# Token inversion rewritten around exponent/mantissa-coded bf16 tokens, with the routing schedule on the Vector and Tensor engines moved to match

A Trainium2 kernel in raw Bass, reviewed for correctness before it was run.

## The reference

~~~python
import numpy as np
import jax
import jax.numpy as jnp
def _softmax(x, axis=-1):
    return jax.nn.softmax(x, axis=axis)
def _gelu(x):
    return jax.nn.gelu(x, approximate=True)
def _silu(x):
    return jax.nn.silu(x)
def _sigmoid(x):
    return jax.nn.sigmoid(x)
def _layernorm(x, axis=-1, eps=1e-05):
    m = jnp.mean(x, axis=axis, keepdims=True)
    v = jnp.var(x, axis=axis, keepdims=True)
    return (x - m) / jnp.sqrt(v + eps)
def _scatter_add(tgt, idx, src, axis=0):
    return tgt.at[idx].add(src)
def _segment_sum(src, seg, n):
    return jax.ops.segment_sum(src, seg, n)
kernel_name = 'mk_cond_resid_d1_seqx_r2_3a38c0'
def setup_inputs(seed: int=0):
    np.random.seed(seed)
    _w = jnp.asarray
    def _rec_inputs():
        import jax
        import jax.numpy as jnp
        _rk = jax.random.key(seed)
        x = -0.0003929 + 0.9999 * jax.random.normal(jax.random.fold_in(_rk, 1), (8, 1024, 512), jnp.float32)
        _lenS = 1024 - jax.random.randint(jax.random.fold_in(_rk, 7), (8,), 0, max(1, 1024 // 4) + 1, jnp.int32)
        _lenS2 = 1024 - jax.random.randint(jax.random.fold_in(_rk, 8), (8,), 0, max(1, 1024 // 4) + 1, jnp.int32)
        itok_BxS_2_50255 = jax.random.randint(jax.random.fold_in(_rk, 11), (8, 1024), 2, 25128, jnp.int32)
        cond_1024 = -0.00920427 + 1.00102 * jax.random.normal(jax.random.fold_in(_rk, 12), (8, 512), jnp.float32)
        return (x, itok_BxS_2_50255, cond_1024)
    x, itok_BxS_2_50255, cond_1024 = _rec_inputs()
    def _L0_cond_setup():
        import jax, jax.numpy as jnp
        import numpy as np
        HASH_PRIME = 5099
        MIN_CAPACITY = 4
        key = jax.random.key(seed)
        ks = jax.random.split(key, 8)
        B, T, D, F, E = (8, 1024, 512, 1024, 16)
        return {'x': jax.random.normal(ks[0], (B, T, D), dtype=jnp.float32), 'token_ids': jax.random.randint(ks[1], (B, T), 0, 50257, dtype=jnp.int32), 'shift_state': jax.random.normal(ks[2], (B, D), dtype=jnp.float32), 'time_maa_k': jax.random.uniform(ks[3], (D,), dtype=jnp.float32), 'time_maa_r': jax.random.uniform(ks[4], (D,), dtype=jnp.float32), 'w_recept': jax.random.normal(ks[5], (D, D), dtype=jnp.float32) * 0.02, 'w_key': jax.random.normal(ks[6], (E, D, F), dtype=jnp.float32) * 0.02, 'w_value': jax.random.normal(ks[7], (E, F, D), dtype=jnp.float32) * 0.02}
    _L0_cond_all = _L0_cond_setup()
    _L0_cond_in = {k: v for k, v in _L0_cond_all.items() if k in ('time_maa_k', 'time_maa_r', 'w_recept', 'w_key', 'w_value')}
    del _L0_cond_all
    return {'x': x, 'itok_BxS_2_50255': itok_BxS_2_50255, 'cond_1024': cond_1024, 'L0_cond_time_maa_k': _L0_cond_in['time_maa_k'], 'L0_cond_time_maa_r': _L0_cond_in['time_maa_r'], 'L0_cond_w_recept': _L0_cond_in['w_recept'], 'L0_cond_w_key': _L0_cond_in['w_key'], 'L0_cond_w_value': _L0_cond_in['w_value']}
def reference(x, itok_BxS_2_50255, cond_1024, L0_cond_time_maa_k, L0_cond_time_maa_r, L0_cond_w_recept, L0_cond_w_key, L0_cond_w_value):
    import jax
    import jax.numpy as jnp
    def _L0_cond_ref(x, token_ids, shift_state, time_maa_k, time_maa_r, w_recept, w_key, w_value):
        import jax, jax.numpy as jnp
        import numpy as np
        HASH_PRIME = 5099
        MIN_CAPACITY = 4
        B, T, D = x.shape
        E = w_key.shape[0]
        N = B * T
        C = max(MIN_CAPACITY, N // E)
        xprev = jnp.concatenate([shift_state[:, None, :], x[:, :-1]], axis=1)
        dxprev = xprev - x
        xk = x + dxprev * time_maa_k
        xr = x + dxprev * time_maa_r
        e_idx = token_ids.reshape(N).astype(jnp.int32) * HASH_PRIME % E
        onehot = (e_idx[:, None] == jnp.arange(E, dtype=jnp.int32)[None, :]).astype(jnp.int32)
        pos = jnp.take_along_axis(jnp.cumsum(onehot, axis=0), e_idx[:, None], axis=1)[:, 0] - 1
        keep = pos < C
        slot = jnp.where(keep, e_idx * C + pos, E * C)
        xk_flat = xk.reshape(N, D)
        buf = jnp.zeros((E * C + 1, D), dtype=x.dtype).at[slot].set(xk_flat)
        expert_in = buf[:E * C].reshape(E, C, D)
        h = jnp.square(jax.nn.relu(jnp.einsum('ecd,edf->ecf', expert_in, w_key)))
        expert_out = jnp.einsum('ecf,efd->ecd', h, w_value)
        out_pad = jnp.concatenate([expert_out.reshape(E * C, D), jnp.zeros((1, D), dtype=x.dtype)], axis=0)
        y = out_pad[slot].reshape(B, T, D)
        r = jax.nn.sigmoid(jnp.einsum('btd,ed->bte', xr, w_recept))
        return r * y
    x = x + _L0_cond_ref(x, itok_BxS_2_50255, cond_1024, L0_cond_time_maa_k, L0_cond_time_maa_r, L0_cond_w_recept, L0_cond_w_key, L0_cond_w_value)
    return x
_drawn_inputs = setup_inputs
def setup_inputs(seed=0):
    import zlib
    import numpy as np
    out = dict(_drawn_inputs(seed))
    spreads = {}
    factors = {'cond_1024': 8.0, 'L0_cond_time_maa_r': 8.0, 'L0_cond_w_recept': 6.101}
    for name, (base, spread) in spreads.items():
        noise = np.random.default_rng([zlib.crc32(name.encode()), seed]).standard_normal(out[name].shape)
        drawn = base * np.exp(spread * noise) if base else spread * noise
        out[name] = jnp.asarray(drawn.astype(out[name].dtype))
    for name, factor in factors.items():
        out[name] = (out[name] * factor).astype(out[name].dtype)
    return out
~~~

## The kernel before

This version passed the check below.

Parts that the change does not touch are left out, as marked.

~~~python
import math
from contextlib import ExitStack
import concourse.bass as bass
from concourse import mybir
F32 = mybir.dt.float32
F32R = mybir.dt.float32r
BF16 = mybir.dt.bfloat16
I32 = mybir.dt.int32
ALU = mybir.AluOpType
ACT = mybir.ActivationFunctionType
AX_X = mybir.AxisListType.X
HASH_PRIME = 5099
P = 128
RAW_SLOTS = 3
H_SLOTS = 3
X_SLOTS = 3
BLOCK = 32
MIX_SLOTS = 5
JB = 2
def moe_token_shift(nc, x, pairs, xs_t, ids, maa_k, maa_r, w_recept_t, w_key, w_value, out, gates):
    B, T = ids.shape
    E, D, F = w_key.shape
    N = B * T
    C = N // E
    J = N // P
    ST = C // P
    A = N // P
    G = N // C
    Q = P // BLOCK
    DQ = D // Q
    SB = C // BLOCK
    GB = T // C
    JG = J // JB
    KD, KF = D // P, F // P
    assert E & (E - 1) == 0 and E * C == N and T & (T - 1) == 0 and T % J == 0 and T % C == 0
    assert D == 512 and F == 2 * D and ST == KD == Q == 4 and KF == 8 and G == 16
    assert DQ == KD * BLOCK
    unhash = pow(HASH_PRIME, -1, E)
    CHUNK = F
    FPC = CHUNK // D
    NCH = KD + KF // FPC
    N_CONST = 8
    PE_COUNT, PE_DROP, PE_INVERT, PE_SPREAD = 12, 22, 41, 44
    DVE_ROUTE = (6, 8, 14, 16, 18, 19, 24, 25, 26, 28, 29, 30, 32, 33, 34, 36, 37, 42, 45)
    HALF = C // 2
    WARM = 8
    BANKS = 7
    SIG_AFTER = [(KD + 1, KD + 2, KD + 3, KD + 3)] + [
        tuple(g * KD + a for a in (KD + 2, KD + 2, KD + 3, KD + 3)) for g in range(1, G)]
    FIRST_XK = (60, 61, 62, 63)
    FIRST_KEY = (46, 49, 52, 55)
    TAIL = ((0, D // 2), (D // 2, D))
    with ExitStack() as ctx:
        def sb(name, shape, dt):
            return ctx.enter_context(nc.sbuf_tensor(name, shape, dt))
        def psum(name):
            return ctx.enter_context(nc.psum_tensor(name, [P, 512], F32))
        def sem(name):
            return ctx.enter_context(nc.semaphore(name))
        ident = sb("ident", [P, P], F32)
        maar = sb("maar", [P, KD], F32)
        keep_r = sb("keep_r", [P, KD], F32)
        maak = sb("maak", [P, KD], F32)
        sigmoid_table = sb("sigmoid_table", [P, 1], F32)
        mask = sb("mask", [P, A], F32)
        row_tok = sb("row_tok", [P, A], I32)
        row_pair = sb("row_pair", [P, E * SB], I32)
        raw = sb("raw", [P, RAW_SLOTS, CHUNK], F32)
        gate = sb("gate", [P, ST, D], F32)
        phase1_words = []
        with ExitStack() as phase1:
            def p1(name, shape, dt=F32):
                phase1_words.append(math.prod(shape[1:]))
                return phase1.enter_context(nc.sbuf_tensor(name, shape, dt))
            xT = p1("xT", [P, X_SLOTS, KD, 1 + C])
            wr_raw = p1("wr_raw", [P, KD, D])
            wr_hi = p1("wr_hi", [P, KD, D], F32R)
            wr_lo = p1("wr_lo", [P, KD, D], F32R)
            mix = p1("mix", [P, MIX_SLOTS, C])
            xr_hi = p1("xr_hi", [P, 2, KD, C], F32R)
            xr_lo = p1("xr_lo", [P, 2, KD, C], F32R)
        pair_odd = sb("pair_odd", [P, SB, 2 * DQ], F32)
        wv_hi = sb("wv_hi", [P, KF, D], F32R)
        wv_lo = sb("wv_lo", [P, KF, D], F32R)
        hid = sb("hid", [P, H_SLOTS, C], F32)
        h_hi = sb("h_hi", [P, KF, C], F32R)
        h_lo = sb("h_lo", [P, KF, C], F32R)
        sb("phase1_rest", [P, sum(phase1_words) - 4 * KF * C - H_SLOTS * C - SB * 2 * DQ], F32)
        with ExitStack() as routing:
            def rt(name, shape, dt=F32):
                return routing.enter_context(nc.sbuf_tensor(name, shape, dt))
            residue = rt("residue", [P, E], I32)
            residue_b = rt("residue_b", [P, E], BF16)
            segment = rt("segment", [P, E, J], BF16)
            onehot = rt("onehot", [P, E, J], BF16)
            cum = rt("cum", [P, E, J])
            prod = rt("prod", [P, E, J])
            tri = rt("tri", [P, P], BF16)
            ones = rt("ones", [P, P], BF16)
            totals = rt("totals", [P, E], BF16)
            drop_total = rt("drop_total", [P, 1], BF16)
            index_b = rt("index_b", [P, P, JB], BF16)
            index_j = rt("index_j", [P, J], BF16)
            oh_b = rt("oh_b", [P, JG, P, JB], BF16)
            oh_a = rt("oh_a", [P, JG, A, JB], BF16)
            oh_aw = rt("oh_aw", [P, JG, 2, A, JB], BF16)
            b_b = rt("b_b", [P, J], BF16)
            a_b = rt("a_b", [P, J], BF16)
            wide = {name: rt(name, [P, J], dt) for name, dt in (
                ("id_i", I32), ("id_low", I32), ("id_low_b", BF16), ("e_i", I32), ("e_f", F32),
                ("slot_keep", F32), ("within", F32), ("keep", F32), ("drop", F32), ("drop_cum", F32),
                ("drop_rank", F32), ("slot_drop", F32), ("slot_diff", F32), ("slot_i", I32),
                ("b_i", I32), ("a_i", I32), ("ones_j", F32))}
            slot_base = rt("slot_base", [P, E])
            off = rt("off", [P, E])
            filled = rt("filled", [P, E])
            empty = rt("empty", [P, E])
            empty_incl = rt("empty_incl", [P, E])
            empty_excl = rt("empty_excl", [P, E])
            lane = rt("lane", [P, 1])
            slot_pos = rt("slot_pos", [P, ST])
            select = rt("select", [P, Q, Q, BLOCK])
            lane_i = rt("lane_i", [P, 1], I32)
            quarter_i = rt("quarter_i", [P, 1], I32)
            quarter = rt("quarter", [P, 1])
            tok_j = rt("tok_j", [P, A])
            tok_f = rt("tok_f", [P, A])
            zeros = rt("zeros", [P, P + C], BF16)
        id_i = wide["id_i"][:, :]
        wk_hi = sb("wk_hi", [P, KD, F], F32R)
        wk_lo = sb("wk_lo", [P, KD, F], F32R)
        xrow = sb("xrow", [P, ST, D], F32)
        pair_even = sb("pair_even", [P, SB, 2 * DQ], F32)
        prev_t = sb("prev_t", [P, 2, C], F32)
        cur_t = sb("cur_t", [P, 2, C], F32)
        xk_hi = sb("xk_hi", [P, KD, C], F32R)
        xk_lo = sb("xk_lo", [P, KD, C], F32R)
        pair = [pair_even, pair_odd]
        group_gate = [gate, wr_raw]
        acc = [psum(f"acc{i}") for i in range(BANKS)]
        rt_bank = psum("rt_bank")
        count_ps = rt_bank[:, 0:2 * E]
        drop_ps = rt_bank[:, 2 * E:2 * E + 1]
        inv_ps = rt_bank[:, P:P + 2 * A]
        tok_ps = rt_bank[:, 2 * P:2 * P + Q * A]
        def receptance_bank(g, t):
            return acc[(g * ST + t) % BANKS]
        def up_bank(e, m):
            return acc[(G * ST + e * (KF + ST) + m) % BANKS]
        def down_bank(e, t):
            return up_bank(e, KF + t)
        s_ids = sem("s_ids")
        s_maak = sem("s_maak")
        s_wrec = [sem(f"s_wrec{k}") for k in range(KD)]
        s_mix_left = sem("s_mix_left")
        s_maar = sem("s_maar")
        s_x_left = sem("s_x_left")
        s_zeros = sem("s_zeros")
        s_keep = sem("s_keep")
        s_left = sem("s_left")
        s_hi_left = sem("s_hi_left")
        s_lo_left = sem("s_lo_left")
        s_term = sem("s_term")
        s_raw = [sem(f"s_raw{i}") for i in range(RAW_SLOTS)]
        s_x = [[sem(f"s_x{b}{k}") for k in range(KD)] for b in range(X_SLOTS)]
        s_store = [[sem(f"s_store{b}{t}") for t in range(ST)] for b in range(2)]
        s_cur = [sem(f"s_cur{t}") for t in range(ST)]
        s_pair = [sem(f"s_pair{b}") for b in range(2)]
        s_gat = [sem(f"s_gat{t}") for t in range(ST)]
        s_scat = [sem(f"s_scat{t}") for t in range(ST)]
        s_zero = sem("s_zero")
        s_ident = sem("s_ident")
        s_table = sem("s_table")
        s_const = sem("s_const")
        s_index = sem("s_index")
        s_route = sem("s_route")
        s_totals = sem("s_totals")
        s_drops = sem("s_drops")
        s_count = sem("s_count")
        s_oh = sem("s_oh")
        s_inv = sem("s_inv")
        s_tok = sem("s_tok")
        s_spread = sem("s_spread")
        s_rows = sem("s_rows")
# ... lines 185 to 257 left out
                    for k in range(KD):
                        load_group(g + X_SLOTS, k)
                for c in range(KD):
                    if FIRST_KEY[c] // KD == g:
                        load_weight(RAW_SLOTS + c)
                store_gates(g)
            for n in range(RAW_SLOTS + KD, E * NCH):
                load_weight(n)
            for t in range(ST - 1):
                sp.wait_ge(s_scat[t], 16 * E)
            sp.wait_ge(s_scat[ST - 1], 16 * (E - 1 + len(TAIL)))
        @block.gpsimd
        def _(pool):
            small_ints = {"allow_small_or_imprecise_dtypes": True}
            pool.memset(ident[:, :], 0.0).then_inc(s_zero, 1)
            pool.wait_ge(s_zero, 1)
            pool.affine_select(out=ident[:, :], in_=ident[:, :], compare_op=ALU.not_equal, fill=1.0,
                               base=0, pattern=[[-1, P]], channel_multiplier=1).then_inc(s_ident, 1)
            pool.iota(residue[:, :], [[unhash, E]], base=0, channel_multiplier=0).then_inc(s_table, 1)
            pool.wait_ge(s_maar, 16)
            pool.tensor_scalar(keep_r[:, :], maar[:, :], -1.0, 1.0, ALU.mult, ALU.add).then_inc(s_keep, 1)
            pool.wait_ge(s_mix_left, 1)
            pool.tensor_copy(xr_hi[:, 0, 0, 0:HALF], mix[:, 0, 0:HALF]).then_inc(s_hi_left, 1)
            pool.wait_ge(s_mix, 1)
            pool.tensor_copy(xr_hi[:, 0, 0, HALF:C], mix[:, 0, HALF:C]).then_inc(s_hi_right, 1)
            pool.memset(segment[:, :, :], 1.0).then_inc(s_zero, 1)
            pool.wait_ge(s_zero, 2)
            pool.memset(segment[:, :, 0:1], 0.0).then_inc(s_table, 1)
            pool.memset(tri[:, :], 1.0).then_inc(s_zero, 1)
            pool.memset(ones[:, :], 1.0).then_inc(s_const, 1)
            pool.wait_ge(s_zero, 3)
            pool.affine_select(out=tri[:, :], in_=tri[:, :], compare_op=ALU.is_gt, fill=0.0,
                               base=0, pattern=[[1, P]], channel_multiplier=-1).then_inc(s_const, 1)
            pool.iota(slot_base[:, :], [[C, E]], base=-1, channel_multiplier=0,
                      **small_ints).then_inc(s_const, 1)
            pool.memset(wide["ones_j"][:, :], 1.0).then_inc(s_const, 1)
            pool.iota(lane[:, :], [[0, 1]], base=0, channel_multiplier=1,
                      **small_ints).then_inc(s_const, 1)
            pool.iota(lane_i[:, :], [[0, 1]], base=0, channel_multiplier=1).then_inc(s_const, 1)
            pool.iota(slot_pos[:, :], [[P, ST]], base=0, channel_multiplier=1,
                      **small_ints).then_inc(s_const, 1)
            pool.iota(index_j[:, :], [[1, J]], base=0, channel_multiplier=0,
                      **small_ints).then_inc(s_const, 1)
            pool.iota(index_b[:, :, :], [[1, P], [0, JB]], base=0, channel_multiplier=0,
                      **small_ints).then_inc(s_index, 1)
            def gather(table, e, t, rows, dst, s):
                a = e * ST + t
                pool.indirect_dma_start(dst, None, table,
                                        bass.IndirectOffsetOnAxis(rows[:, a:a + 1], 0)).then_inc(s, 16)
            def gather_cur(e, t):
                if e > 0:
                    pool.wait_ge(s_scat[t], 16 * e)
                gather(x, e, t, row_tok, xrow[:, t, :], s_cur[t])
            def gather_gate(e, t):
                if e > 0:
                    pool.wait_ge(s_res, (e - 1) * ST + t + 1)
                gather(gates, e, t, row_tok, gate[:, t, :], s_gat[t])
            def gather_pairs(e):
                if e >= 2:
                    pool.wait_ge(s_block, 2 * KD * (e - 1))
                for i in range(SB):
                    a = e * SB + i
                    pool.indirect_dma_start(pair[e % 2][:, i, :], None, pairs,
                                            bass.IndirectOffsetOnAxis(row_pair[:, a:a + 1], 0)).then_inc(
                                                s_pair[e % 2], 16)
            def scatter(e, t):
                a = e * ST + t
                pool.wait_ge(s_res, e * ST + t + 1)
                pool.indirect_dma_start(out, bass.IndirectOffsetOnAxis(row_tok[:, a:a + 1], 0),
                                        xrow[:, t, :], None).then_inc(s_scat[t], 16)
            def scatter_tail(part):
                lo, hi = TAIL[part]
                t = ST - 1
                a = E * ST - 1
                pool.wait_ge(s_res, E * ST + part)
                pool.indirect_dma_start(out, bass.IndirectOffsetOnAxis(row_tok[:, a:a + 1], 0),
                                        xrow[:, t, lo:hi], None,
                                        element_offset=lo).then_inc(s_scat[t], 16)
            pool.wait_ge(s_rows, 1)
# ... lines 337 to 463 left out
        def _(dve):
# ... lines 465 to 473 left out
            def over(w, n):
                return w.unsqueeze(1).to_broadcast([P, n, w.shape[1]])
            def by_group(w, n):
                return w.rearrange("p (g i) -> p g i", i=JB).unsqueeze(2).to_broadcast(
                    [P, w.shape[1] // JB, n, JB])
            def each_group(w, n):
                return w.unsqueeze(1).to_broadcast([P, n, w.shape[1], JB])
            def by_slots(w):
                return w[:, :, :].rearrange("p e j -> p j e")
            def routing():
                dve.wait_ge(s_table, 1)
                step(dve.tensor_scalar(residue[:, :], residue[:, :], E - 1, None, ALU.bitwise_and))
                step(dve.tensor_copy(residue_b[:, :], residue[:, :]), False)
                dve.wait_ge(s_ids, 16)
                step(dve.tensor_scalar(v["id_low"], v["id_i"], E - 1, None, ALU.bitwise_and))
                step(dve.tensor_copy(v["id_low_b"], v["id_low"]))
                step(dve.tensor_tensor(onehot[:, :, :], over(v["id_low_b"], E), over_j(residue_b),
                                       ALU.is_equal))
                yield
                dve.wait_ge(s_table, 2)
                dve.wait_ge(s_const, N_CONST)
                step(dve.tensor_tensor_scan(cum[:, :, :].rearrange("p e j -> p (e j)"),
                                            segment[:, :, :].rearrange("p e j -> p (e j)"),
                                            onehot[:, :, :].rearrange("p e j -> p (e j)"), 0.0,
                                            ALU.mult, ALU.add))
                dve.tensor_copy(totals[:, :], cum[:, :, J - 1]).then_inc(s_totals, 1)
                step(dve.tensor_scalar(v["e_i"], v["id_low"], HASH_PRIME % E, None, ALU.mult))
                step(dve.tensor_scalar(v["e_i"], v["e_i"], E - 1, None, ALU.bitwise_and))
                step(dve.tensor_copy(v["e_f"], v["e_i"]), False)
                yield
                dve.wait_ge(s_count, 1)
                step(dve.tensor_tensor(off[:, :], count_ps[:, 0:E], slot_base[:, :], ALU.add), False)
                step(dve.tensor_scalar(filled[:, :], count_ps[:, E:2 * E], float(C), None, ALU.min))
                step(dve.tensor_tensor(cum[:, :, :], cum[:, :, :], over_j(off), ALU.add), False)
                step(dve.tensor_scalar(empty[:, :], filled[:, :], -1.0, float(C), ALU.mult, ALU.add))
                yield
                step(dve.tensor_tensor(prod[:, :, :], cum[:, :, :], onehot[:, :, :], ALU.mult), False)
                step(dve.tensor_tensor_scan(empty_incl[:, :], v["ones_j"][:, 0:E], empty[:, :], 0.0,
                                            ALU.mult, ALU.add))
                yield
                step(dve.tensor_reduce(v["slot_keep"], by_slots(prod), AX_X, ALU.add), False)
                step(dve.tensor_tensor(empty_excl[:, :], empty_incl[:, :], empty[:, :], ALU.subtract))
                yield
                step(dve.scalar_tensor_tensor(v["within"], v["e_f"], -float(C), v["slot_keep"],
                                              ALU.mult, ALU.add))
                step(dve.tensor_scalar(v["drop"], v["within"], float(C), None, ALU.is_ge))
                step(dve.tensor_tensor_scan(v["drop_cum"], v["ones_j"], v["drop"], 0.0, ALU.mult,
                                            ALU.add))
                dve.tensor_copy(drop_total[:, :], v["drop_cum"][:, J - 1:J]).then_inc(s_drops, 1)
                step(dve.tensor_scalar(v["keep"], v["within"], float(C), None, ALU.is_lt), False)
                yield
                dve.wait_ge(s_count, 2)
                step(dve.tensor_scalar(v["drop_rank"], v["drop_cum"], drop_ps[:, 0:1], -1.0,
                                       ALU.add, ALU.add))
                step(dve.tensor_tensor(prod[:, :, :], over(v["drop_rank"], E), over_j(empty_excl),
                                       ALU.is_ge))
                yield
                step(dve.tensor_tensor(prod[:, :, :], prod[:, :, :], over_j(filled), ALU.mult))
                yield
                step(dve.tensor_reduce(v["slot_drop"], by_slots(prod), AX_X, ALU.add))
                yield
                step(dve.tensor_tensor(v["slot_drop"], v["slot_drop"], v["drop_rank"], ALU.add))
                step(dve.tensor_tensor(v["slot_diff"], v["slot_keep"], v["slot_drop"], ALU.subtract))
                step(dve.tensor_tensor(v["slot_diff"], v["slot_diff"], v["keep"], ALU.mult))
                step(dve.tensor_tensor(v["slot_i"], v["slot_diff"], v["slot_drop"], ALU.add))
                step(dve.tensor_scalar(v["a_i"], v["slot_i"], P.bit_length() - 1, None,
                                       ALU.logical_shift_right), False)
                step(dve.tensor_scalar(v["b_i"], v["slot_i"], P - 1, None, ALU.bitwise_and))
                step(dve.tensor_copy(a_b[:, :], v["a_i"]), False)
                step(dve.tensor_copy(b_b[:, :], v["b_i"]))
                yield
                dve.wait_ge(s_index, 1)
                for q in range(4):
                    js = slice(q * J // 4, (q + 1) * J // 4)
                    gs = slice(q * JG // 4, (q + 1) * JG // 4)
                    step(dve.tensor_tensor(oh_b[:, gs, :, :], by_group(b_b[:, js], P),
                                           each_group(index_b[:, :, :], JG // 4), ALU.is_equal), q == 3)
                    yield
                step(dve.tensor_tensor(oh_a[:, :, :, :], by_group(a_b[:, :], A),
                                       each_group(index_b[:, 0:A, :], JG), ALU.is_equal))
                yield
                step(dve.tensor_scalar(oh_aw[:, :, 0, :, :], oh_a[:, :, :, :], lane[:, 0:1], None,
                                       ALU.mult), False)
                yield
                dve.tensor_tensor(oh_aw[:, :, 1, :, :], oh_a[:, :, :, :], by_group(index_j[:, :], A),
                                  ALU.mult).then_inc(s_oh, 1)
                step(dve.tensor_tensor(mask[:, :].rearrange("p (e t) -> p e t", t=ST),
                                       slot_pos[:, :].unsqueeze(1).to_broadcast([P, E, ST]),
                                       filled[:, :].unsqueeze(2).to_broadcast([P, E, ST]), ALU.is_lt),
                     False)
                yield
                dve.wait_ge(s_ident, 1)
                step(dve.tensor_copy(select[:, :, :, :],
                                     ident[:, :].rearrange("p (b r) -> p b r", b=Q).unsqueeze(2)
                                     .to_broadcast([P, Q, Q, BLOCK])), False)
                dve.wait_ge(s_inv, 1)
                step(dve.tensor_copy(tok_j[:, :], inv_ps[:, A:2 * A]))
                dve.scalar_tensor_tensor(tok_f[:, :], inv_ps[:, 0:A], float(J), tok_j[:, :],
                                         ALU.mult, ALU.add).then_inc(s_tok, 1)
                dve.wait_ge(s_tok, 1)
                step(dve.tensor_copy(row_tok[:, :], tok_f[:, :]))
                step(dve.tensor_scalar(quarter_i[:, :], lane_i[:, :], BLOCK.bit_length() - 1, None,
                                       ALU.logical_shift_right))
                step(dve.tensor_copy(quarter[:, :], quarter_i[:, :]))
                yield
                dve.wait_ge(s_spread, 1)
                dve.tensor_scalar(row_pair[:, :].rearrange("p (a b) -> p b a", b=Q),
                                  tok_ps[:, :].rearrange("p (b a) -> p b a", b=Q), float(Q),
                                  quarter[:, 0:1], ALU.mult, ALU.add).then_inc(s_rows, 1)
                yield
            def mix_left():
                slot = mix[:, 0, 0:HALF]
                before, here = xT[:, 0, 0, 0:HALF], xT[:, 0, 0, 1:1 + HALF]
                factor = maar[:, 0:1]
                dve.wait_ge(s_x_left, 16)
                dve.tensor_tensor(slot, before, here, ALU.subtract).then_inc(s_left, 1)
                dve.wait_ge(s_left, 1)
                dve.wait_ge(s_maar, 16)
                dve.scalar_tensor_tensor(slot, slot, factor, here, ALU.mult, ALU.add).then_inc(s_mix_left, 1)
            def split_left():
                dve.wait_ge(s_hi_left, 1)
                dve.tensor_tensor(xr_lo[:, 0, 0, 0:HALF], mix[:, 0, 0:HALF],
                                  xr_hi[:, 0, 0, 0:HALF].bitcast(F32), ALU.subtract).then_inc(s_lo_left, 1)
            def mix_xr(n):
                g, k = divmod(n, KD)
                first = HALF if n == 0 else 0
                slot = mix[:, n % MIX_SLOTS, first:C]
                dve.wait_ge(s_term, n + 1)
                dve.scalar_tensor_tensor(slot, xT[:, g % X_SLOTS, k, first:C], maar[:, k:k + 1],
                                         slot, ALU.mult, ALU.add).then_inc(s_mix, 1)
            def split_xr(n):
                g, k = divmod(n, KD)
                first = HALF if n == 0 else 0
                if n == 0:
                    dve.wait_ge(s_hi_right, 1)
                else:
                    dve.wait_ge(s_rhi, n)
                dve.tensor_tensor(xr_lo[:, g % 2, k, first:C], mix[:, n % MIX_SLOTS, first:C],
                                  xr_hi[:, g % 2, k, first:C].bitcast(F32),
                                  ALU.subtract).then_inc(s_rlo, 1)
            def split_weight(n):
                dve.wait_ge(s_whi, n + 1)
                dve.tensor_tensor(weight_dst(n, wk_lo, wv_lo), raw[:, n % RAW_SLOTS, :],
                                  weight_dst(n, wk_hi, wv_hi).bitcast(F32), ALU.subtract).then_inc(s_wlo, 1)
            def mix_xk(e, c):
# ... lines 619 to 624 left out
                for half, dst in enumerate((prev, cur)):
                    first = half * DQ + c * BLOCK
                    dve.transpose(dst.rearrange("p (s r) -> p s r", r=BLOCK),
                                  pair[e % 2][:, :, first:first + BLOCK]).then_inc(s_block, 1)
                dve.wait_ge(s_block, 2 * n + 2)
                dve.tensor_tensor(prev, prev, cur, ALU.subtract).then_inc(s_xdiff, 1)
                dve.wait_ge(s_xdiff, n + 1)
                dve.scalar_tensor_tensor(prev, prev, maak[:, c:c + 1], cur,
                                         ALU.mult, ALU.add).then_inc(s_xk, 1)
            def split_xk(e, k):
                dve.wait_ge(s_xhi, e * KD + k + 1)
                dve.tensor_tensor(xk_lo[:, k, :], prev_t[:, k % 2, :], xk_hi[:, k, :].bitcast(F32),
                                  ALU.subtract).then_inc(s_xlo, 1)
            def square(n):
                dve.wait_ge(s_relu, n + 1)
                h = hid[:, n % H_SLOTS, :]
                dve.tensor_tensor(h, h, h, ALU.mult).then_inc(s_sq, 1)
            def split_hidden(n):
                dve.wait_ge(s_hhi, n + 1)
                dve.tensor_tensor(h_lo[:, n % KF, :], hid[:, n % H_SLOTS, :],
                                  h_hi[:, n % KF, :].bitcast(F32), ALU.subtract).then_inc(s_hlo, 1)
            def result(e, t):
# ... lines 647 to 650 left out
                dve.scalar_tensor_tensor(gate[:, t, :], down_bank(e, t)[:, :], mask[:, n:n + 1], gate[:, t, :],
                                         ALU.mult, ALU.mult).then_inc(s_y, 1)
                dve.wait_ge(s_y, n + 1)
                dve.tensor_tensor(xrow[:, t, :], gate[:, t, :], xrow[:, t, :], ALU.add).then_inc(s_res, 1)
            def split_w_recept(k):
                dve.wait_ge(s_wrhi, k + 1)
                dve.tensor_tensor(wr_lo[:, k, :], wr_raw[:, k, :], wr_hi[:, k, :].bitcast(F32),
                                  ALU.subtract).then_inc(s_wrlo, 1)
            def result_tail(part):
# ... lines 660 to 667 left out
                dve.scalar_tensor_tensor(gate[:, t, lo:hi], bank[:, 0:hi - lo], mask[:, n:n + 1],
                                         gate[:, t, lo:hi], ALU.mult, ALU.mult).then_inc(s_y, 1)
                dve.wait_ge(s_y, n + 1 + part)
                dve.tensor_tensor(xrow[:, t, lo:hi], gate[:, t, lo:hi], xrow[:, t, lo:hi],
                                  ALU.add).then_inc(s_res, 1)
            route = routing()
            dve.memset(zeros[:, :], 0.0).then_inc(s_zeros, 1)
# ... lines 675 to 687 left out
            for r in range(KD, G * KD):
# ... lines 689 to 693 left out
                if r in FIRST_KEY:
                    split_weight(FIRST_KEY.index(r))
                if r in DVE_ROUTE:
                    next(route)
                if r == FIRST_XK[0]:
# ... lines 699 to 743 left out
        def _(pe):
            def triple(bank, hi, lo, m_hi, m_lo, first, last):
                pe.matmul(bank, hi, m_hi, start=first, stop=False)
                pe.matmul(bank, hi, m_lo, start=False, stop=False)
                return pe.matmul(bank, lo, m_hi, start=False, stop=last)
            def warm():
                pe.wait_ge(s_zeros, 1)
                for i in range(WARM):
                    pe.matmul(rt_bank[:, :], zeros[:, 0:P], zeros[:, P:P + C], start=True, stop=True)
            def first_pass(k, tiles, stationary, moving, first=False):
                for t in tiles:
                    pe.matmul(receptance_bank(0, t)[:, :], stationary[:, 0, k, t * P:(t + 1) * P], moving[:, k, :],
                              start=first, stop=False)
            def receptance_left():
                left, right = range(0, ST // 2), range(ST // 2, ST)
# ... lines 759 to 767 left out
                first_pass(0, right, xr_hi, wr_lo)
                pe.wait_ge(s_rlo, 1)
                first_pass(0, right, xr_lo, wr_hi)
            def receptance_passes(k):
                pe.wait_ge(s_wrhi, k + 1)
                pe.wait_ge(s_rhi, k)
                first_pass(k, range(ST), xr_hi, wr_hi)
                pe.wait_ge(s_rlo, k + 1)
                first_pass(k, range(ST), xr_lo, wr_hi)
                pe.wait_ge(s_wrlo, k + 1)
                first_pass(k, range(ST), xr_hi, wr_lo)
            def receptance(g, k):
                pe.wait_ge(s_rlo, g * KD + k + 1)
                if g == 0:
                    pe.wait_ge(s_wrlo, k + 1)
                for t in range(ST):
                    if k == 0 and g * ST + t >= BANKS:
                        pe.wait_ge(s_sig, g * ST + t - BANKS + 1)
                    rows = slice(t * P, (t + 1) * P)
                    mm = triple(receptance_bank(g, t)[:, :], xr_hi[:, g % 2, k, rows], xr_lo[:, g % 2, k, rows],
                                wr_hi[:, k, :], wr_lo[:, k, :], k == 0, k == KD - 1)
                    if k == KD - 1:
                        mm.then_inc(s_R, 1)
            def count():
                pe.wait_ge(s_totals, 1)
                pe.matmul(count_ps[:, 0:E], tri[:, :], totals[:, :], start=True, stop=True)
                pe.matmul(count_ps[:, E:2 * E], ones[:, :], totals[:, :], start=True,
                          stop=True).then_inc(s_count, 1)
            def count_drops():
                pe.wait_ge(s_drops, 1)
                pe.matmul(drop_ps[:, 0:1], tri[:, :], drop_total[:, :], start=True,
                          stop=True).then_inc(s_count, 1)
            def invert():
                pe.wait_ge(s_oh, 1)
                for j in range(J):
                    jg, i = divmod(j, JB)
                    mm = pe.matmul(inv_ps[:, 0:2 * A], oh_b[:, jg, :, i],
                                   oh_aw[:, jg, :, :, i].rearrange("p h a -> p (h a)"),
                                   start=(j == 0), stop=(j == J - 1))
                mm.then_inc(s_inv, 1)
            def spread():
                pe.wait_ge(s_tok, 1)
                for b in range(Q):
                    mm = pe.matmul(tok_ps[:, b * A:(b + 1) * A],
                                   select[:, b, :, :].rearrange("p q r -> p (q r)"), tok_f[:, :],
                                   start=True, stop=True)
                mm.then_inc(s_spread, 1)
            def up(e, m):
                n = e * KF + m
                if m == BANKS:
                    pe.wait_ge(s_relu, e * KF + 1)
                elif e == 0:
                    pe.wait_ge(s_sig, G * ST + m - BANKS + 1)
                elif m < BANKS - ST:
                    pe.wait_ge(s_relu, (e - 1) * KF + KF + ST - BANKS + m + 1)
                else:
                    pe.wait_ge(s_y, (e - 1) * ST + m - (BANKS - ST) + 1)
                cols = slice(m * P, (m + 1) * P)
                for k in range(KD):
                    if m == 0:
                        pe.wait_ge(s_wlo, e * NCH + k + 1)
                        pe.wait_ge(s_xlo, e * KD + k + 1)
                    mm = triple(up_bank(e, m)[:, :], wk_hi[:, k, cols], wk_lo[:, k, cols], xk_hi[:, k, :],
                                xk_lo[:, k, :], k == 0, k == KD - 1)
                mm.then_inc(s_U, 1)
            def down(e, t, ks):
                if ks[0] == 0:
                    pe.wait_ge(s_relu, e * KF + KF + t - BANKS + 1)
                rows = slice(t * P, (t + 1) * P)
                for k in ks:
                    if t == 0:
                        if k % FPC == 0:
                            pe.wait_ge(s_wlo, e * NCH + KD + k // FPC + 1)
                        pe.wait_ge(s_hlo, e * KF + k + 1)
                    mm = triple(down_bank(e, t)[:, :], h_hi[:, k, rows], h_lo[:, k, rows], wv_hi[:, k, :], wv_lo[:, k, :],
                                k == 0, k == KF - 1)
                if ks[-1] == KF - 1:
                    mm.then_inc(s_D, 1)
            def down_tail(part):
                lo, hi = TAIL[part]
                t = ST - 1
# ... lines 849 to 851 left out
                for k in range(KF):
                    mm = triple(bank[:, 0:hi - lo], h_hi[:, k, rows], h_lo[:, k, rows],
                                wv_hi[:, k, lo:hi], wv_lo[:, k, lo:hi], k == 0, k == KF - 1)
                mm.then_inc(s_D, 1)
            warm()
            for g in range(G):
                for k in range(KD):
# ... lines 859 to 862 left out
                    else:
                        receptance(g, k)
                    for part, at in ((count, PE_COUNT), (count_drops, PE_DROP),
                                     (invert, PE_INVERT), (spread, PE_SPREAD)):
                        if g * KD + k == at:
                            part()
# ... lines 869 to 880 left out
def kernel(**inputs):
# ... lines 882 to 888 left out
    B, T, D = x.shape
    E, _, F = w_key.shape
    xs = _np.concatenate([cond[:, None, :], x], axis=1)
    q, c, r = P // BLOCK, D // P, BLOCK
    arrays = {
        "x": _np.ascontiguousarray(x).reshape(B * T, D),
# ... lines 895 to 906 left out
    }
    nc = _bacc.Bacc("TRN2", target_bir_lowering=False, num_devices=1)
    args = [nc.dram_tensor(name, a.shape, _mybir.dt.from_np(a.dtype), kind="ExternalInput").ap()
            for name, a in arrays.items()]
    out = nc.dram_tensor("out", (B * T, D), _mybir.dt.float32, kind="ExternalOutput").ap()
    gates = nc.dram_tensor("gates", (B * T, D), _mybir.dt.float32, kind="Internal").ap()
# ... lines 913 to 916 left out
~~~

## The change

The routing step inverts the token-to-slot map with one-hot matmuls, which until now carried two planes: the lane and the column of each token. The change packs a whole token number into one bf16 value, with the lane in the exponent and the column in the top six mantissa bits. One plane of half the width then suffices, and the integer is recovered by bitcasting PSUM and shifting right. The spread matmul becomes bf16 as well, and the PE and DVE schedule points move one step earlier.

~~~diff
--- before.py
+++ after.py
@@ -38,11 +38,14 @@
     unhash = pow(HASH_PRIME, -1, E)
     CHUNK = F
     FPC = CHUNK // D
     NCH = KD + KF // FPC
-    N_CONST = 8
-    PE_COUNT, PE_DROP, PE_INVERT, PE_SPREAD = 12, 22, 41, 44
-    DVE_ROUTE = (6, 8, 14, 16, 18, 19, 24, 25, 26, 28, 29, 30, 32, 33, 34, 36, 37, 42, 45)
+    N_CONST = 7
+    EXP_BASE = 63
+    TOKEN_SHIFT = 23 - (J.bit_length() - 1)
+    TOKEN_BASE = EXP_BASE * J
+    PE_COUNT, PE_DROP, PE_INVERT, PE_SPREAD = 12, 22, 40, 43
+    DVE_ROUTE = (6, 8, 14, 16, 18, 19, 24, 25, 26, 28, 29, 30, 32, 33, 34, 36, 41, 44)
     HALF = C // 2
     WARM = 8
     BANKS = 7
     SIG_AFTER = [(KD + 1, KD + 2, KD + 3, KD + 3)] + [
@@ -99,12 +102,13 @@
             ones = rt("ones", [P, P], BF16)
             totals = rt("totals", [P, E], BF16)
             drop_total = rt("drop_total", [P, 1], BF16)
             index_b = rt("index_b", [P, P, JB], BF16)
-            index_j = rt("index_j", [P, J], BF16)
+            token_bits = rt("token_bits", [P, J], I32)
+            token_b = rt("token_b", [P, J], BF16)
             oh_b = rt("oh_b", [P, JG, P, JB], BF16)
             oh_a = rt("oh_a", [P, JG, A, JB], BF16)
-            oh_aw = rt("oh_aw", [P, JG, 2, A, JB], BF16)
+            oh_aw = rt("oh_aw", [P, JG, A, JB], BF16)
             b_b = rt("b_b", [P, J], BF16)
             a_b = rt("a_b", [P, J], BF16)
             wide = {name: rt(name, [P, J], dt) for name, dt in (
                 ("id_i", I32), ("id_low", I32), ("id_low_b", BF16), ("e_i", I32), ("e_f", F32),
@@ -116,16 +120,16 @@
             filled = rt("filled", [P, E])
             empty = rt("empty", [P, E])
             empty_incl = rt("empty_incl", [P, E])
             empty_excl = rt("empty_excl", [P, E])
-            lane = rt("lane", [P, 1])
             slot_pos = rt("slot_pos", [P, ST])
-            select = rt("select", [P, Q, Q, BLOCK])
+            select = rt("select", [P, Q, Q, BLOCK], BF16)
             lane_i = rt("lane_i", [P, 1], I32)
             quarter_i = rt("quarter_i", [P, 1], I32)
             quarter = rt("quarter", [P, 1])
-            tok_j = rt("tok_j", [P, A])
-            tok_f = rt("tok_f", [P, A])
+            tok_b = rt("tok_b", [P, A], BF16)
+            tok_i = rt("tok_i", [P, A], I32)
+            pair_i = rt("pair_i", [P, Q * A], I32)
             zeros = rt("zeros", [P, P + C], BF16)
         id_i = wide["id_i"][:, :]
         wk_hi = sb("wk_hi", [P, KD, F], F32R)
         wk_lo = sb("wk_lo", [P, KD, F], F32R)
@@ -140,9 +144,9 @@
         acc = [psum(f"acc{i}") for i in range(BANKS)]
         rt_bank = psum("rt_bank")
         count_ps = rt_bank[:, 0:2 * E]
         drop_ps = rt_bank[:, 2 * E:2 * E + 1]
-        inv_ps = rt_bank[:, P:P + 2 * A]
+        inv_ps = rt_bank[:, P:P + A]
         tok_ps = rt_bank[:, 2 * P:2 * P + Q * A]
         def receptance_bank(g, t):
             return acc[(g * ST + t) % BANKS]
         def up_bank(e, m):
@@ -290,15 +294,13 @@
                                base=0, pattern=[[1, P]], channel_multiplier=-1).then_inc(s_const, 1)
             pool.iota(slot_base[:, :], [[C, E]], base=-1, channel_multiplier=0,
                       **small_ints).then_inc(s_const, 1)
             pool.memset(wide["ones_j"][:, :], 1.0).then_inc(s_const, 1)
-            pool.iota(lane[:, :], [[0, 1]], base=0, channel_multiplier=1,
-                      **small_ints).then_inc(s_const, 1)
             pool.iota(lane_i[:, :], [[0, 1]], base=0, channel_multiplier=1).then_inc(s_const, 1)
             pool.iota(slot_pos[:, :], [[P, ST]], base=0, channel_multiplier=1,
                       **small_ints).then_inc(s_const, 1)
-            pool.iota(index_j[:, :], [[1, J]], base=0, channel_multiplier=0,
-                      **small_ints).then_inc(s_const, 1)
+            pool.iota(token_bits[:, :], [[1, J]], base=TOKEN_BASE,
+                      channel_multiplier=J).then_inc(s_const, 1)
             pool.iota(index_b[:, :, :], [[1, P], [0, JB]], base=0, channel_multiplier=0,
                       **small_ints).then_inc(s_index, 1)
             def gather(table, e, t, rows, dst, s):
                 a = e * ST + t
@@ -551,13 +553,14 @@
                     yield
                 step(dve.tensor_tensor(oh_a[:, :, :, :], by_group(a_b[:, :], A),
                                        each_group(index_b[:, 0:A, :], JG), ALU.is_equal))
                 yield
-                step(dve.tensor_scalar(oh_aw[:, :, 0, :, :], oh_a[:, :, :, :], lane[:, 0:1], None,
-                                       ALU.mult), False)
-                yield
-                dve.tensor_tensor(oh_aw[:, :, 1, :, :], oh_a[:, :, :, :], by_group(index_j[:, :], A),
+                step(dve.tensor_scalar(token_bits[:, :], token_bits[:, :], TOKEN_SHIFT, None,
+                                       ALU.logical_shift_left))
+                step(dve.tensor_copy(token_b[:, :], token_bits[:, :].bitcast(F32)))
+                dve.tensor_tensor(oh_aw[:, :, :, :], oh_a[:, :, :, :], by_group(token_b[:, :], A),
                                   ALU.mult).then_inc(s_oh, 1)
+                yield
                 step(dve.tensor_tensor(mask[:, :].rearrange("p (e t) -> p e t", t=ST),
                                        slot_pos[:, :].unsqueeze(1).to_broadcast([P, E, ST]),
                                        filled[:, :].unsqueeze(2).to_broadcast([P, E, ST]), ALU.is_lt),
                      False)
@@ -566,20 +569,21 @@
                 step(dve.tensor_copy(select[:, :, :, :],
                                      ident[:, :].rearrange("p (b r) -> p b r", b=Q).unsqueeze(2)
                                      .to_broadcast([P, Q, Q, BLOCK])), False)
                 dve.wait_ge(s_inv, 1)
-                step(dve.tensor_copy(tok_j[:, :], inv_ps[:, A:2 * A]))
-                dve.scalar_tensor_tensor(tok_f[:, :], inv_ps[:, 0:A], float(J), tok_j[:, :],
-                                         ALU.mult, ALU.add).then_inc(s_tok, 1)
-                dve.wait_ge(s_tok, 1)
-                step(dve.tensor_copy(row_tok[:, :], tok_f[:, :]))
+                dve.tensor_copy(tok_b[:, :], inv_ps[:, :]).then_inc(s_tok, 1)
+                step(dve.tensor_scalar(tok_i[:, :], inv_ps[:, :].bitcast(I32), TOKEN_SHIFT, None,
+                                       ALU.logical_shift_right))
+                step(dve.tensor_scalar(row_tok[:, :], tok_i[:, :], -TOKEN_BASE, None, ALU.add), False)
                 step(dve.tensor_scalar(quarter_i[:, :], lane_i[:, :], BLOCK.bit_length() - 1, None,
                                        ALU.logical_shift_right))
-                step(dve.tensor_copy(quarter[:, :], quarter_i[:, :]))
+                step(dve.tensor_scalar(quarter[:, :], quarter_i[:, :], float(-Q * TOKEN_BASE), None, ALU.add))
                 yield
                 dve.wait_ge(s_spread, 1)
+                step(dve.tensor_scalar(pair_i[:, :], tok_ps[:, :].bitcast(I32), TOKEN_SHIFT, None,
+                                       ALU.logical_shift_right))
                 dve.tensor_scalar(row_pair[:, :].rearrange("p (a b) -> p b a", b=Q),
-                                  tok_ps[:, :].rearrange("p (b a) -> p b a", b=Q), float(Q),
+                                  pair_i[:, :].rearrange("p (b a) -> p b a", b=Q), float(Q),
                                   quarter[:, 0:1], ALU.mult, ALU.add).then_inc(s_rows, 1)
                 yield
             def mix_left():
                 slot = mix[:, 0, 0:HALF]
@@ -800,17 +804,16 @@
             def invert():
                 pe.wait_ge(s_oh, 1)
                 for j in range(J):
                     jg, i = divmod(j, JB)
-                    mm = pe.matmul(inv_ps[:, 0:2 * A], oh_b[:, jg, :, i],
-                                   oh_aw[:, jg, :, :, i].rearrange("p h a -> p (h a)"),
+                    mm = pe.matmul(inv_ps[:, :], oh_b[:, jg, :, i], oh_aw[:, jg, :, i],
                                    start=(j == 0), stop=(j == J - 1))
                 mm.then_inc(s_inv, 1)
             def spread():
                 pe.wait_ge(s_tok, 1)
                 for b in range(Q):
                     mm = pe.matmul(tok_ps[:, b * A:(b + 1) * A],
-                                   select[:, b, :, :].rearrange("p q r -> p (q r)"), tok_f[:, :],
+                                   select[:, b, :, :].rearrange("p q r -> p (q r)"), tok_b[:, :],
                                    start=True, stop=True)
                 mm.then_inc(s_spread, 1)
             def up(e, m):
                 n = e * KF + m
~~~

## The check

The check is the build for the chip, then a run in the instruction-level simulator with its race detector on. The run must end, and the outputs must be finite and agree with the reference within bounds. The ways it can end:

A. it passes
B. a data race: two accesses to the same memory (SBUF, PSUM or DRAM) that nothing orders, a PSUM bank conflict among them
C. a semaphore race: a wait that different increments can meet, or an increment or clear that is not ordered with a wait and can change what the wait sees
D. deadlock or hang: instructions wait on each other for ever, whether the build finds the cycle, the simulator stops, or the run times out
E. NaN or inf turns up in an output or on the way
F. wrong values: finite, but they differ from the reference by more than the check allows
G. a read of memory that was never written or still holds another tile's data, or an access out of bounds
H. the build refuses the kernel: no space, an operand or instruction that the hardware rules do not allow, or a check of the builder such as low-precision accumulation
I. the chip stops the program with an error

## The review, before the run

**Encoding.** J = 64, so `TOKEN_SHIFT` = 17 and `TOKEN_BASE` = 4032. The iota gives 4032 + 64p + j, at most 12223. Shifted left by 17, this is exponent 63+p (63..190) with j in the top six mantissa bits. It is positive, normal, below 2^31 as an int and exact in bf16. Slots form a permutation, so each `inv_ps` element sums one nonzero product and zeros, and is exact. Safe.

**Decoding.** `tok_i` is 4032 + token, and `row_tok` subtracts 4032. `quarter` is q − 16128, and 4·(token + 4032) + q − 16128 = 4·token + q. The selection matmul has one-hot bf16 weights, so it is exact too. Safe.

**s_const.** Increments come from ones, tri, slot_base, ones_j, lane_i, slot_pos and token_bits. That is seven, and `N_CONST = 7`. Safe.

**Local ordering.** The shift and the copy to `token_b` each go through a waiting `step`. `s_oh` follows `oh_aw`, after the waits on `oh_b` and `oh_a`. Safe.

**Space.** `oh_aw` halves by 8 KiB, while the additions are under 3 KiB. The late routing tiles slide to lower addresses, but the gathers that overwrite that region wait for `s_rows`. Safe.

**Generator steps against calls.** `routing()` is advanced only by `if r in DVE_ROUTE: next(route)` in the code shown. Before, it had 19 yields: ten up to `b_b`, four for `oh_b`, then `oh_a`, `oh_aw` lane, `oh_aw` column plus mask, quarter, and `row_pair`. The old `DVE_ROUTE` has 19 entries, an exact match.

The change removes the yield after the lane product but adds one after `.then_inc(s_oh, 1)`. The yield after `mask` is still there, since it lies between two hunks. So there are still 19 yields. The new tuple drops 37 and ends `34, 36, 41, 44`, which is 18 entries.

The trips now land as follows:
- r = 36 runs `oh_aw`.
- r = 41 runs only `mask`.
- r = 44 runs select, `tok_b`, `tok_i`, `row_tok` and `quarter`.
- No call remains for the segment that waits `s_spread`, writes `row_pair` and increments `s_rows`.

The PE points 40 and 43 fit `oh_aw` at 36, tokens at 41 and `row_pair` at 44. The tuple was therefore written for `oh_aw` and `mask` in one segment.

**Consequence.** PE at step 43 waits for `s_tok`, which DVE raises at r = 44. That resolves, because the group 12 slot only needs group 10 finished, which PE does before `spread`. Then `pool.wait_ge(s_rows, 1)` is never met. No indirect gather or scatter is issued. The pair gather that `mix_xk` needs is never issued, and SP's waits on `s_scat` can never be met. Only an unseen drain of `route` in the omitted lines would save it. The exact 19/19 match before, and the trailing `yield`, argue against one.

**PSUM bank.** `inv_ps` (columns 128..191) and `tok_ps` (256..511) share `rt_bank`. `s_tok` is now raised by the `tok_b` copy, and DVE reads `inv_ps` again for `tok_i`. With that segment at r = 41, the `s_rlo` ≥ 44 wait in `receptance(10, 3)` would order the read before `spread`.

With the segment at r = 44, `s_rlo` can already be 44. The old schedule shows this: DVE at 42 waited on an invert placed after receptance 41, so the split lags by at most one step. `spread` may then write the bank while `tok_i` reads it. The Trainium skill, "PSUM — Partial Sum Buffer", asks for ordering by bank and quadrant, not by address. The bytes are disjoint, and PE probably still has twelve receptance matmuls to run when DVE reads, so a real overlap is less likely. A strict bank check could still report it first.

The least trusted place is the yield count of `routing()` against `DVE_ROUTE`.

Chances: A 6, B 17, C 1, D 71, E 1, F 1, G 1, H 1, I 1.

Forecast: D.

## The result

The version failed with a data race.

~~~text
PsumBankConflict: PSUM bank conflict (core 0): PE WRITE(rt_bank) and the earlier DVE READ(rt_bank) both use PSUM bank 7, partitions 0-31, and nothing orders them: the earlier instruction is DVE instruction #154 and engine PE is only synchronized with DVE instructions through #153. Two engines may not access one 2048-byte PSUM bank within the same 32-partition quadrant at the same time, reads included and whether or not their bytes overlap (here partitions 0-127 on DVE and 0-127 on PE): the bank is one single-ported RAM per partition and the hardware does not arbitrate. On trn2 the NEFF runs to completion and NRT reports TRAINIUM_NC_ERROR_TYPE_PSUM_COLLISION (NRT_EXEC_COMPLETED_WITH_ERR, code 1004), a colliding read can return corrupted data and a colliding Activation or DVE write is mostly dropped; measured for every pairing of a PE write, an Activation read or write and a DVE read or write in one block, clean across quadrants and across banks. Order the two with a semaphore wait, or put them on different banks. (neuron-cc's scheduler fences such pairs, in a pass concourse does not run; Tile serializes the accesses to each PSUM bank.)
Prior Instruction I-4127 : DVE TensorScalarPtr out=[dt.int32@tok_i_set:[[64, 128], [1, 64]]] in=[dt.int32@rt_bank_set+128:[[512, 128], [1, 64]], 17] op0=AluOpType.logical_shift_right reverse0=False op1=AluOpType.bypass reverse1=False apply_transpose=False is_tensor_scalar_addr=False is_scalar_tensor_tensor=False is_tensor_tensor_scan=False negate_second_output=False  update:S[s_route]++1
Current Instruction I-6642 :  PE Matmult wait:S[s_tok]>=1 out=[dt.float32@rt_bank_set+256:[[512, 128], [1, 64]]] in=[dt.bfloat16@tok_b_set:[[64, 128], [1, 64]], dt.bfloat16@select_set:[[512, 128], [1, 128]]] start_tensor_calc=True stop_tensor_calc=True tile_size=(128, 128) tile_position=(0, 0) 
~~~

## The repair

A later version passed the same check. Against the failing version:

~~~diff
--- before.py
+++ after.py
@@ -553,32 +553,31 @@
                     yield
                 step(dve.tensor_tensor(oh_a[:, :, :, :], by_group(a_b[:, :], A),
                                        each_group(index_b[:, 0:A, :], JG), ALU.is_equal))
                 yield
                 step(dve.tensor_scalar(token_bits[:, :], token_bits[:, :], TOKEN_SHIFT, None,
                                        ALU.logical_shift_left))
                 step(dve.tensor_copy(token_b[:, :], token_bits[:, :].bitcast(F32)))
                 dve.tensor_tensor(oh_aw[:, :, :, :], oh_a[:, :, :, :], by_group(token_b[:, :], A),
                                   ALU.mult).then_inc(s_oh, 1)
-                yield
                 step(dve.tensor_tensor(mask[:, :].rearrange("p (e t) -> p e t", t=ST),
                                        slot_pos[:, :].unsqueeze(1).to_broadcast([P, E, ST]),
                                        filled[:, :].unsqueeze(2).to_broadcast([P, E, ST]), ALU.is_lt),
                      False)
                 yield
                 dve.wait_ge(s_ident, 1)
                 step(dve.tensor_copy(select[:, :, :, :],
                                      ident[:, :].rearrange("p (b r) -> p b r", b=Q).unsqueeze(2)
                                      .to_broadcast([P, Q, Q, BLOCK])), False)
                 dve.wait_ge(s_inv, 1)
-                dve.tensor_copy(tok_b[:, :], inv_ps[:, :]).then_inc(s_tok, 1)
                 step(dve.tensor_scalar(tok_i[:, :], inv_ps[:, :].bitcast(I32), TOKEN_SHIFT, None,
                                        ALU.logical_shift_right))
+                dve.tensor_copy(tok_b[:, :], inv_ps[:, :]).then_inc(s_tok, 1)
                 step(dve.tensor_scalar(row_tok[:, :], tok_i[:, :], -TOKEN_BASE, None, ALU.add), False)
                 step(dve.tensor_scalar(quarter_i[:, :], lane_i[:, :], BLOCK.bit_length() - 1, None,
                                        ALU.logical_shift_right))
                 step(dve.tensor_scalar(quarter[:, :], quarter_i[:, :], float(-Q * TOKEN_BASE), None, ALU.add))
                 yield
                 dve.wait_ge(s_spread, 1)
                 step(dve.tensor_scalar(pair_i[:, :], tok_ps[:, :].bitcast(I32), TOKEN_SHIFT, None,
                                        ALU.logical_shift_right))
                 dve.tensor_scalar(row_pair[:, :].rearrange("p (a b) -> p b a", b=Q),
~~~

## Which parts matter

Each of these was run through the same check:

- only the part of the repair at lines 562 to 562 (from `yield`) of the failing version: failed with a data race, as before
- only the part of the repair at lines 573 to 576 (from `dve.tensor_copy(tok_b[:, :], inv_ps[:, :]).then_inc(s_tok, 1)`) of the failing version: deadlocked ("DeadlockException: Deadlock detected! / simulate(): machine quiescent with 53 timeline(s) still parked — deadlock: /   core 0 I-2579: parked on SemWait { wait: SyncWait { sync_type: semaphore, id: 165, ant_name: Some("s_rows"), wait_mode: sem_ge_imm, wait_value: Some(1), wait_reg: None }, receive_overhead_ns: 8 }")

## Why

**The reported fault.** Two instructions on different engines use `rt_bank`, and nothing orders them. In the failing version DVE reads `inv_ps` twice, in this order:

- `dve.tensor_copy(tok_b[:, :], inv_ps[:, :]).then_inc(s_tok, 1)`
- the `tok_i` shift, which reads `inv_ps[:, :].bitcast(I32)`

The first read raises `s_tok`. That semaphore releases `spread()` on PE, which begins with `pe.wait_ge(s_tok, 1)` and writes `tok_ps`. `inv_ps` is `rt_bank[:, P:P + A]` (columns 128 to 191) and `tok_ps` is `rt_bank[:, 2 * P:2 * P + Q * A]` (columns 256 to 511). The bytes differ, but both lie in one 2 KiB bank on all 128 partitions.

The message matches line by line. The DVE read is at `rt_bank_set+128`, writes `tok_i_set`, and is DVE instruction #154. The PE write is at `rt_bank_set+256` and 64 columns wide, which is trip `b = 0` of the loop in `spread()`. It carries `wait:S[s_tok]>=1`. PE is "only synchronized with DVE instructions through #153", and the instruction just before the shift is the `tok_b` copy that raises `s_tok`.

The version before the change had no such gap. Its last read of `inv_ps` was the `scalar_tensor_tensor` that wrote `tok_f`, and that instruction itself raised `s_tok`.

**A second, independent fault.** `routing()` has 19 yields and `DVE_ROUTE` has 18 entries. The sixteenth call (r = 36) runs `oh_aw`, the seventeenth (r = 41) only `mask`, and the eighteenth (r = 44) the segment with `tok_b` and `tok_i`. No call reaches the last segment, which holds `.then_inc(s_rows, 1)`.

In code order, Pool's `pool.wait_ge(s_rows, 1)` stands before its gathers. The only increment shown belongs to that last DVE segment, which is never emitted. The wait can therefore never be met.

**Why the race came first.** Nothing on the path to `spread()` needs `s_rows`. PE passes the wait in `spread()` once `s_tok` is raised at r = 44, and the detector stops there. In the reorder-only run the deadlock was reported with the machine quiescent, which is later.

**The repair.** The part runs separate the two edits:

- Removing the `yield` alone still fails with a data race. That edit cures the missing `s_rows` and does not remove the race.
- Moving the `tok_b` copy below the `tok_i` shift, alone, removes the race and leaves the deadlock on `s_rows`. Now the last reader of `inv_ps` raises `s_tok`, so PE cannot write the bank until both reads are done. This is a real ordering edge and not a silenced check.

Both edits are needed to pass.

**Not settled.** The text of the race in the yield-only run is not printed. There the read would be issued at r = 41. If the pair is the same, `s_rlo` ≥ 44 in `receptance(10, 3)` does not cover the read. That would mean the split raising that count precedes the routing call in DVE order, but the loop lines that place it are left out. The body of `step` is left out too. Whether it orders the shift before the moved copy is not shown.

## On a chip

The Trainium skill's "PSUM — Partial Sum Buffer" says a TensorE write and a VectorE read on one bank and quadrant at once raise `PSUM_COLLISION` (status 1004) and mostly give the reader wrong data, which here would spoil `tok_i` and the row indices in `row_tok`. Whether the two would overlap in time on a chip is not shown. This version would also be expected to hang there, since by the code nothing raises `s_rows`.

## The review in hindsight

The review found the exact pair, `tok_i` reading `inv_ps` against `spread` writing `tok_ps`, but gave it 17 and forecast D. The deadlock it preferred is real, as the reorder-only run shows, but it is not what fails first.

The step that went wrong is "PE probably still has twelve receptance matmuls to run when DVE reads, so a real overlap is less likely." That weighs timing. The review had itself said that the bank needs ordering and that `s_rlo` can already be 44 at r = 44, which left `s_tok`, raised one instruction before the second read, as the only edge into `spread` it could rely on.

It did say that "A strict bank check could still report it first", but did not follow that through. It had already worked out that PE's wait on `s_tok` "resolves". It followed that `spread` runs before the machine goes quiet over `s_rows`, so an unordered pair there would be met before any deadlock report.

The remark that at r = 41 the `s_rlo` ≥ 44 wait "would order the read before `spread`" was assumed. Nothing printed places `split_xr(43)` after that routing call, and the yield-only run still raced.

The count of 19 yields against 18 calls was correct.

## What to carry to other kernels

When a change rewrites or reorders the reads of a PSUM tile, check that the semaphore that releases the next writer of that bank shows all the reads complete, for example because the last read or a later compute instruction of the reading engine raises it, even if the writer touches other columns. Judge such a pair by its ordering edges and not by how likely the two are to overlap, because the race detector reports missing order. When two faults are found, ask which the run meets first: the simulator here reported the deadlock once the machine was quiet, so a race on a path that still runs can be reported before it. For code emitted by a generator, count yields against calls whenever either side changes.
